# A change to a kernel

A Trainium2 kernel in Tile. Each change is traced through the code before it is run; then its result is given, and at the end why.

## The inputs

From the reference program:

~~~python
kernel_name = 'mk_recurrent_d2_jaxref_r4_5bc175'
~~~

The reference program's inputs, by name, type and shape:

~~~text
L0_attn_x: float32 [4, 1024, 256]
L0_attn_Wz: float32 [256, 256]
L0_attn_bz: float32 [256]
L0_attn_Wh: float32 [256, 256]
L0_attn_bh: float32 [256]
L0_ffn_gate_weight: float32 [16, 256]
L0_ffn_e_bias: float32 [16]
L0_ffn_gate_proj: float32 [16, 128, 256]
L0_ffn_up_proj: float32 [16, 128, 256]
L0_ffn_down_proj: float32 [16, 256, 128]
L1_attn_theta: float32 [16, 16]
L1_attn_W_c: float32 [256, 256]
L1_attn_b_c: float32 [256]
L1_ffn_router_w: float32 [16, 256]
L1_ffn_correction_bias: float32 [16]
L1_ffn_gate_w: float32 [16, 256, 64]
L1_ffn_up_w: float32 [16, 256, 64]
L1_ffn_down_w: float32 [16, 64, 256]
L1_ffn_shared_gate_w: float32 [512, 256]
L1_ffn_shared_up_w: float32 [512, 256]
L1_ffn_shared_down_w: float32 [256, 512]
~~~

## The kernel

This version passes the check below. Lines that stand in the diff are not repeated here, as marked.

~~~python
from contextlib import ExitStack
import concourse.bass as bass
import concourse.tile as tile
from concourse import mybir
# ... lines 5 to 10 stand in the diff
P = 128
B, S, D = 4, 1024, 256
NT = S // P
KC = D // P
# ... lines 15 to 21 stand in the diff
TWO_PI_ANY = (6.28125, 0.00193500518798828125, 3.0199159819567e-07)
INV_2PI = 0.15915494309189535
MAGIC = 12582912.0
HALF_PI = 1.5707963267948966
@with_exitstack
def two_layer_kernel(
    ctx: ExitStack,
    tc: tile.TileContext,
    x: bass.AP,
    wzh: bass.AP,
# ... lines 32 to 40 stand in the diff
    r1w: bass.AP,
    r1b: bass.AP,
    gu1w: bass.AP,
    d1w: bass.AP,
    gus1w: bass.AP,
    ds1w: bass.AP,
    out: bass.AP,
):
    nc = tc.nc
    const = ctx.enter_context(tc.tile_pool(name="const", bufs=1))
    wpool = ctx.enter_context(tc.tile_pool(name="wpool", bufs=1))
    xpool = ctx.enter_context(tc.tile_pool(name="xpool", bufs=1))
    work = ctx.enter_context(tc.tile_pool(name="work", bufs=2))
    small = ctx.enter_context(tc.tile_pool(name="small", bufs=2))
# ... lines 55 to 86 stand in the diff
    nc.sync.dma_start(out=wc_sb, in_=wc)
    bc_sb = const.tile([P, D], F32, tag="bc", name="bc_sb")
    nc.sync.dma_start(out=bc_sb, in_=bc.partition_broadcast(P))
    r1w_sb = const.tile([P, KC, E], F32, tag="r1w", name="r1w_sb")
    nc.sync.dma_start(out=r1w_sb, in_=r1w)
    r1b_sb = const.tile([P, E], F32, tag="r1b", name="r1b_sb")
    nc.sync.dma_start(out=r1b_sb, in_=r1b.partition_broadcast(P))
    ident = const.tile([P, P], F32, tag="ident", name="ident")
    make_identity(nc, ident)
    sel = const.tile([E, E // 2, 2, P // 2], F32, tag="sel", name="sel")
    nc.gpsimd.memset(sel, 0.0)
    nc.gpsimd.affine_select(
        out=sel,
        in_=sel,
        compare_op=ALU.not_equal,
        fill=1.0,
        base=0,
# ... lines 104 to 119 stand in the diff
        at = src
        for part in parts:
            nc.vector.scalar_tensor_tensor(dst, tmp, -part, at, ALU.mult, ALU.add)
            at = dst
        nc.vector.scalar_tensor_tensor(dst, dst, -1.0, dst, ALU.mult, ALU.max)
    cth_tmp = const.tile([P, KC], F32, tag="cth_tmp", name="cth_tmp")
# ... lines 126 to 154 stand in the diff
                for s in range(NS):
                    nc.tensor.transpose(tp[:, s * P : (s + 1) * P], xn[:, s, kc * P : (kc + 1) * P], ident)
                if kc == 0:
                    nc.vector.tensor_copy(xnT[:, kc, q * TB : (q + 1) * TB], tp)
                else:
# ... lines 160 to 176 stand in the diff
            eq.rearrange(flat), place.rearrange(flat), float(quota), eq.rearrange(flat), ALU.is_le, ALU.mult
        )
        nc.vector.tensor_tensor(gt, gt, eq, ALU.add)
        return gt
    def two_of_four(v, tag):
# ... lines 182 to 249 stand in the diff
        sg = work.tile([P, TB], F32, tag="sg", name="sg", bufs=4)
        nc.scalar.activation(sg, g, AF.Silu)
# ... lines 252 to 264 stand in the diff
                            ps,
                            lhsT=wzh_sb[:, kc, c0 : c0 + P],
                            rhs=xnT[:, kc, cols],
                            start=(kc == 0),
# ... lines 269 to 366 stand in the diff
                        lhsT=projT[:, kc, t * P : (t + 1) * P],
                        rhs=projT[:, kc, cols],
                        start=(kc == 0),
                        stop=(kc == KC - 1),
                    )
                es = work.tile([P, TB], F32, tag="act", name="es", bufs=4)
# ... lines 373 to 385 stand in the diff
                es = score(t)
                if last is not None:
# ... lines 388 to 422 stand in the diff
                u = slice(j * P, (j + 1) * P)
                return gate_up(s1_sb[:, 0, :, u], s1_sb[:, 1, :, u], xr)
            j -= NSH
            u = slice(j * P, (j + 1) * P)
            wide = bank("tp", 2)
            nc.tensor.matmul(
                wide,
                lhsT=sel[:, j].rearrange("k h i -> k (h i)"),
                rhs=combT[:, cols],
                start=True,
                stop=True,
            )
            h = gate_up(gu1_sb[:, 0, :, u], gu1_sb[:, 1, :, u], xr)
            nc.vector.tensor_tensor(h, h, wide, ALU.mult)
            return h
        def down(j, h):
            w = ds1_sb[:, j, :] if j < NSH else d1_sb[:, j - NSH, :]
            for kc in range(KC):
                nc.tensor.matmul(
                    yT[kc], lhsT=w[:, kc * P : (kc + 1) * P], rhs=h, start=(j == 0), stop=(j == NCH - 1)
                )
        last = None
        for j in range(NCH):
            h = hidden(j)
            if last is not None:
                down(*last)
            last = (j, h)
        down(*last)
        gT = []
        for kc in range(KC):
            g = work.tile([P, TB], F32, tag="sg", name="gT", bufs=4)
            nc.scalar.activation(g, yT[kc], AF.Silu)
            gT.append(g)
        for s0 in range(0, NS, 2):
            tp = bank("tp", 2)
            for s in (s0, s0 + 1):
                for kc in range(KC):
# ... lines 460 to 480 stand in the diff
    L0, L1 = "L0_ffn_", "L1_ffn_"
    gate0, up0, down0 = (i[L0 + n] for n in ("gate_proj", "up_proj", "down_proj"))
    by_channel = lambda w: w.transpose(1, 0, 2).reshape(D, -1)
    return {
        "x": i["L0_attn_x"],
        "wzh": _rows(np.concatenate([i["L0_attn_Wz"].T, i["L0_attn_Wh"].T], axis=1)),
# ... lines 487 to 495 stand in the diff
        "r1w": _rows(i[L1 + "router_w"].T),
        "r1b": i[L1 + "correction_bias"],
        "gu1w": np.stack([_rows(by_channel(i[L1 + n])) for n in ("gate_w", "up_w")], axis=1),
        "d1w": _rows(i[L1 + "down_w"].reshape(-1, D)),
        "gus1w": np.stack([_rows(i[L1 + n].T) for n in ("shared_gate_w", "shared_up_w")], axis=1),
        "ds1w": _rows(i[L1 + "shared_down_w"].T),
    }
def kernel(**inputs):
    import numpy as np
    import concourse.bacc as bacc
    from concourse.bass_utils import run_bass_kernel_spmd
    nc = bacc.Bacc("TRN2", target_bir_lowering=False, num_devices=1)
    arrays, args = {}, []
    for name, a in _laid_out({k: np.asarray(v) for k, v in inputs.items()}, np).items():
        a = np.ascontiguousarray(a)
        arrays[f"in_{name}_dram"] = a
        args.append(
            nc.dram_tensor(f"in_{name}_dram", a.shape, mybir.dt.from_np(a.dtype), kind="ExternalInput").ap()
        )
    args.append(nc.dram_tensor("out_dram", (B, S, D), F32, kind="ExternalOutput").ap())
    with tile.TileContext(nc) as tc:
        two_layer_kernel(tc, *args)
    r = run_bass_kernel_spmd(nc, [arrays], core_ids=[0])
    return r.results[0]["out_dram"]
~~~

## The check

Each version is built for the chip and then run in the instruction-level simulator with its race detector on. The run must end, and the outputs must be finite and agree with the reference within bounds. A version can fail by a data race, a semaphore race, a deadlock, NaN or inf, wrong values, a read of memory that it has not written, or a refusal by the build. The simulator fills memory that was never written with NaN and refuses most reads of bytes that still belong to an earlier tile. Tile gives a tile its slot at its first write; tiles of one tag take their slots in the order in which the code first writes them, while other ready work may be reordered; a deadlock over slots is found when the kernel is built.

## Change 1, to the kernel above

~~~diff
--- before.py
+++ after.py
@@ -5,6 +5,8 @@
 from concourse.masks import make_identity
 from concourse._compat import with_exitstack
 F32 = mybir.dt.float32
+F16 = mybir.dt.float16
+I32 = mybir.dt.int32
 AF = mybir.ActivationFunctionType
 ALU = mybir.AluOpType
 AX = mybir.AxisListType
@@ -15,7 +17,14 @@
 TB = 512
 NQ = S // TB
 NS = TB // P
+XB, RB, YB = 5, 3, 3
 E, G = 16, 4
+TOPK = 4
+GROUPS0 = ((0, 1), (2, 3))
+WE = 3 * D
+def slot_tiles(n):
+    most = n * TOPK // P + E - 1
+    return most + most % 2
 EPS = 1e-5
 BIG = 1e30
 TWO_PI_NORMED = (6.28125, 0.0019353071795864769)
@@ -32,9 +41,7 @@
     b_zh: bass.AP,
     r0w: bass.AP,
     r0b: bass.AP,
-    g0w: bass.AP,
-    u0w: bass.AP,
-    d0w: bass.AP,
+    w0: bass.AP,
     theta: bass.AP,
     wc: bass.AP,
     bc: bass.AP,
@@ -55,32 +62,21 @@
     psum = ctx.enter_context(tc.tile_pool(name="psum", bufs=2, space=bass.MemoryType.PSUM))
     def bank(tag, bufs):
         return psum.tile([P, 512], F32, tag=tag, name=tag, bufs=bufs)
-    xt = []
-    def load_x(b):
-        t = xpool.tile([P, NT, D], F32, tag=f"x{b}", name=f"x{b}")
-        xr = x[b].rearrange("(c p) d -> p c d", p=P)
-        for q in range(NQ):
-            nc.sync.dma_start(out=t[:, q * NS : (q + 1) * NS, :], in_=xr[:, q * NS : (q + 1) * NS, :])
-        xt.append(t)
-    load_x(0)
+    def halves(dram, b):
+        return dram[b].rearrange("(c p) d -> p c d", p=P)
+    def load_half(dram, b, q):
+        t = xpool.tile([P, NS, D], F32, tag="x", name="x_half", bufs=XB)
+        nc.sync.dma_start(out=t, in_=halves(dram, b)[:, q * NS : (q + 1) * NS, :])
+        return t
+    x1 = nc.dram_tensor("x1", (B, S, D), F32).ap()
+    r0w_sb = const.tile([P, KC, E], F32, tag="r0w", name="r0w_sb")
+    nc.sync.dma_start(out=r0w_sb, in_=r0w)
+    r0b_sb = const.tile([P, E], F32, tag="r0b", name="r0b_sb")
+    nc.sync.dma_start(out=r0b_sb, in_=r0b.partition_broadcast(P))
     wzh_sb = const.tile([P, KC, 2 * D], F32, tag="wzh", name="wzh_sb")
     nc.sync.dma_start(out=wzh_sb, in_=wzh)
     bzh_sb = const.tile([P, 2 * KC], F32, tag="bzh", name="bzh_sb")
     nc.sync.dma_start(out=bzh_sb, in_=b_zh)
-    r0w_sb = const.tile([P, KC, E], F32, tag="r0w", name="r0w_sb")
-    nc.sync.dma_start(out=r0w_sb, in_=r0w)
-    r0b_sb = const.tile([P, E], F32, tag="r0b", name="r0b_sb")
-    nc.sync.dma_start(out=r0b_sb, in_=r0b.partition_broadcast(P))
-    g0_sb = wpool.tile([P, KC, E * P], F32, tag="wa", name="g0_sb")
-    u0_sb = wpool.tile([P, KC, E * P], F32, tag="wb", name="u0_sb")
-    d0_sb = wpool.tile([P, E, D], F32, tag="wd", name="d0_sb")
-    for i in range(4):
-        cols = slice(i * 4 * P, (i + 1) * 4 * P)
-        nc.sync.dma_start(out=g0_sb[:, :, cols], in_=g0w[:, :, cols])
-        nc.sync.dma_start(out=u0_sb[:, :, cols], in_=u0w[:, :, cols])
-        nc.sync.dma_start(out=d0_sb[:, i * 4 : (i + 1) * 4, :], in_=d0w[:, i * 4 : (i + 1) * 4, :])
-    for b in range(1, B):
-        load_x(b)
     th_sb = const.tile([P, KC], F32, tag="theta", name="th_sb")
     nc.sync.dma_start(out=th_sb, in_=theta)
     wc_sb = const.tile([P, KC, D], F32, tag="wc", name="wc_sb")
@@ -104,16 +100,40 @@
         pattern=[[-2, E // 2], [-1, 2], [0, P // 2]],
         channel_multiplier=1,
     )
+    NG = max(len(g) for g in GROUPS0) * NT
     runs = {}
     for n in (G, E):
-        m = const.tile([P, NT, n], F32, tag=f"run{n}", name=f"run{n}")
+        m = const.tile([P, NG, n], F32, tag=f"run{n}", name=f"run{n}")
         nc.gpsimd.memset(m, 1.0)
         nc.gpsimd.memset(m[:, :, 0:1], 0.0)
         runs[n] = m
+    starts = {}
+    for n in sorted({len(g) * NT for g in GROUPS0}):
+        m = const.tile([P, E, n], F32, tag=f"start{n}", name=f"start{n}")
+        nc.gpsimd.memset(m, 1.0)
+        nc.gpsimd.memset(m[:, :, 0:1], 0.0)
+        starts[n] = m
+    ones = const.tile([P, P], F32, tag="ones", name="ones")
+    nc.gpsimd.memset(ones, 1.0)
+    before_ = const.tile([P, P], F32, tag="before", name="before_")
+    nc.gpsimd.memset(before_, 1.0)
+    nc.gpsimd.affine_select(
+        out=before_, in_=before_, compare_op=ALU.is_gt, fill=0.0, base=0, pattern=[[1, P]], channel_multiplier=-1
+    )
+    count1 = const.tile([P, P], F32, tag="count1", name="count1")
+    nc.gpsimd.iota(count1, [[1, P]], base=1, channel_multiplier=0, allow_small_or_imprecise_dtypes=True)
+    count0 = const.tile([P, slot_tiles(NG * P)], F32, tag="count0", name="count0")
+    nc.gpsimd.iota(
+        count0, [[1, slot_tiles(NG * P)]], base=0, channel_multiplier=0, allow_small_or_imprecise_dtypes=True
+    )
+    token = const.tile([P, NG], F32, tag="token", name="token")
+    nc.gpsimd.iota(token, [[P, NG]], base=-NG * P // 2, channel_multiplier=1, allow_small_or_imprecise_dtypes=True)
     half_pi = const.tile([P, 1], F32, tag="half_pi", name="half_pi")
     nc.gpsimd.memset(half_pi, HALF_PI)
-    nbz_sb = const.tile([P, KC], F32, tag="nbz", name="nbz_sb")
-    nc.vector.tensor_scalar(nbz_sb, bzh_sb[:, 0:KC], -1.0, None, ALU.mult)
+    hb_sb = const.tile([P, 2 * KC], F32, tag="hb", name="hb_sb")
+    nc.vector.tensor_scalar(hb_sb, bzh_sb, 0.5, None, ALU.mult)
+    b2_sb = const.tile([P, 2 * KC], F32, tag="b2", name="b2_sb")
+    nc.vector.tensor_scalar(b2_sb, bzh_sb, 2.0, None, ALU.mult)
     def cos_reduced(dst, src, tmp, parts):
         nc.vector.tensor_scalar(tmp, src, INV_2PI, MAGIC, ALU.mult, ALU.add)
         nc.vector.tensor_scalar(tmp, tmp, MAGIC, None, ALU.subtract)
@@ -126,29 +146,39 @@
     cth = const.tile([P, KC], F32, tag="cth", name="cth")
     cos_reduced(cth, th_sb, cth_tmp, TWO_PI_ANY)
     nc.scalar.activation(cth, cth, AF.Sin, bias=half_pi, scale=-1.0)
-    def norm_transposed(xb):
-        stats = small.tile([P, NT, 6], F32, tag="stats", name="stats")
-        mv = small.tile([P, NT, 2], F32, tag="mv", name="mv")
-        for c in range(NT):
-            nc.vector.bn_stats(stats[:, c, :], xb[:, c, :])
-            nc.vector.bn_aggr(mv[:, c, :], stats[:, c, :])
-        va = small.tile([P, NT], F32, tag="va", name="va")
+    def norms(halves_):
+        n = len(halves_) * NS
+        mv = small.tile([P, n, 2], F32, tag="mv", name="mv", bufs=1)
+        for i, t in enumerate(halves_):
+            stats = small.tile([P, NS, 6], F32, tag="stats", name="stats")
+            for c in range(NS):
+                nc.vector.bn_stats(stats[:, c, :], t[:, c, :])
+                nc.vector.bn_aggr(mv[:, i * NS + c, :], stats[:, c, :])
+        va = small.tile([P, n], F32, tag="va", name="va", bufs=1)
         nc.vector.tensor_scalar(va, mv[:, :, 1], EPS, None, ALU.add)
-        y = small.tile([P, NT], F32, tag="rstd", name="rstd")
+        y = small.tile([P, n], F32, tag="rstd", name="rstd")
         nc.scalar.activation(y, va, AF.Sqrt)
         nc.vector.reciprocal(y, y)
-        t = small.tile([P, NT], F32, tag="newton", name="newton")
+        t = small.tile([P, n], F32, tag="newton", name="newton", bufs=1)
         nc.vector.tensor_tensor(t, y, y, ALU.mult)
         nc.vector.tensor_tensor(t, t, va, ALU.mult)
         nc.vector.tensor_scalar(t, t, -0.5, 1.5, ALU.mult, ALU.add)
         nc.vector.tensor_tensor(y, y, t, ALU.mult)
-        xnT = work.tile([P, KC, S], F32, tag="xnT", name="xnT")
+        shift = small.tile([P, n], F32, tag="shift", name="shift")
+        nc.vector.scalar_tensor_tensor(shift, mv[:, :, 0], -1.0, y, ALU.mult, ALU.mult)
+        return [(shift[:, i * NS : (i + 1) * NS], y[:, i * NS : (i + 1) * NS]) for i in range(len(halves_))]
+    def norm_transposed(halves_, stat, keep=None):
+        xnT = work.tile([P, KC, S], F32, tag="xnT", name="xnT", bufs=2)
         for q in range(NQ):
-            xn = work.tile([P, NS, D], F32, tag="xn", name="xn")
+            xn = work.tile([P, NS, D], F32, tag="r", name="xn", bufs=RB)
+            shift, rstd = stat[q]
             for s in range(NS):
-                c = q * NS + s
-                nc.vector.tensor_scalar(
-                    xn[:, s, :], xb[:, c, :], mv[:, c, 0:1], y[:, c : c + 1], ALU.subtract, ALU.mult
+                nc.scalar.activation(
+                    xn[:, s, :], halves_[q][:, s, :], AF.Identity, bias=shift[:, s : s + 1], scale=rstd[:, s : s + 1]
+                )
+            if keep is not None:
+                nc.sync.dma_start(
+                    out=keep.rearrange("(c p) d -> p c d", p=P)[:, q * NS : (q + 1) * NS, :], in_=xn
                 )
             for kc in range(KC):
                 tp = bank("tp", 2)
@@ -160,17 +190,18 @@
                     nc.scalar.copy(xnT[:, kc, q * TB : (q + 1) * TB], tp)
         return xnT
     def chosen(v, least, quota, n):
-        shape = [P, NT, n]
+        nt = v.shape[1]
+        shape = [P, nt, n]
         flat = "p t n -> p (t n)"
-        gt = small.tile(shape, F32, tag=f"gt{n}", name=f"gt{n}")
+        gt = small.tile(shape, F32, tag=f"gt{n}", name=f"gt{n}", bufs=1)
         nc.vector.tensor_tensor(gt, v, least.to_broadcast(shape), ALU.is_gt)
-        eq = small.tile(shape, F32, tag=f"eq{n}", name=f"eq{n}")
+        eq = small.tile(shape, F32, tag=f"eq{n}", name=f"eq{n}", bufs=1)
         nc.vector.tensor_tensor(eq, v, least.to_broadcast(shape), ALU.is_equal)
-        above = small.tile([P, NT, 1], F32, tag="above", name="above")
+        above = small.tile([P, nt, 1], F32, tag="above", name="above", bufs=1)
         nc.vector.tensor_reduce(above, gt, AX.X, ALU.add)
-        place = small.tile(shape, F32, tag=f"place{n}", name=f"place{n}")
+        place = small.tile(shape, F32, tag=f"place{n}", name=f"place{n}", bufs=1)
         nc.vector.tensor_tensor_scan(
-            place.rearrange(flat), runs[n].rearrange(flat), eq.rearrange(flat), 0.0, ALU.mult, ALU.add
+            place.rearrange(flat), runs[n][:, 0:nt, :].rearrange(flat), eq.rearrange(flat), 0.0, ALU.mult, ALU.add
         )
         nc.vector.tensor_tensor(place, place, above.to_broadcast(shape), ALU.add)
         nc.vector.scalar_tensor_tensor(
@@ -182,68 +213,170 @@
         m = v.shape[1] // 4
         tt = nc.vector.tensor_tensor
         pair = v.rearrange("p (n two) -> p n two", two=2)
-        hi = small.tile([P, 2 * m], F32, tag=f"hi{tag}", name=f"hi{tag}")
-        lo = small.tile([P, 2 * m], F32, tag=f"lo{tag}", name=f"lo{tag}")
+        hi = small.tile([P, 2 * m], F32, tag=f"hi{tag}", name=f"hi{tag}", bufs=1)
+        lo = small.tile([P, 2 * m], F32, tag=f"lo{tag}", name=f"lo{tag}", bufs=1)
         tt(hi, pair[:, :, 0], pair[:, :, 1], ALU.max)
         tt(lo, pair[:, :, 0], pair[:, :, 1], ALU.min)
         hi2 = hi.rearrange("p (n two) -> p n two", two=2)
         lo2 = lo.rearrange("p (n two) -> p n two", two=2)
-        first = small.tile([P, m], F32, tag=f"first{tag}", name=f"first{tag}")
-        second = small.tile([P, m], F32, tag=f"second{tag}", name=f"second{tag}")
-        rest = small.tile([P, m], F32, tag=f"rest{tag}", name=f"rest{tag}")
+        first = small.tile([P, m], F32, tag=f"first{tag}", name=f"first{tag}", bufs=1)
+        second = small.tile([P, m], F32, tag=f"second{tag}", name=f"second{tag}", bufs=1)
+        rest = small.tile([P, m], F32, tag=f"rest{tag}", name=f"rest{tag}", bufs=1)
         tt(first, hi2[:, :, 0], hi2[:, :, 1], ALU.max)
         tt(second, hi2[:, :, 0], hi2[:, :, 1], ALU.min)
         tt(rest, lo2[:, :, 0], lo2[:, :, 1], ALU.max)
         tt(second, second, rest, ALU.max)
         return first, second
-    def route(xnT, rw, rb, masked_low):
-        shape = [P, NT, E]
+    def route(xnTs, rw, rb, masked_low):
+        nt = len(xnTs) * NT
+        shape = [P, nt, E]
         flat = "p t e -> p (t e)"
         lg = bank("tp", 2)
-        for c in range(NT):
-            for kc in range(KC):
-                nc.tensor.matmul(
-                    lg[:, c * E : (c + 1) * E],
-                    lhsT=xnT[:, kc, c * P : (c + 1) * P],
-                    rhs=rw[:, kc, :],
-                    start=(kc == 0),
-                    stop=(kc == KC - 1),
-                )
+        for i, xnT in enumerate(xnTs):
+            for c in range(NT):
+                at = (i * NT + c) * E
+                for kc in range(KC):
+                    nc.tensor.matmul(
+                        lg[:, at : at + E],
+                        lhsT=xnT[:, kc, c * P : (c + 1) * P],
+                        rhs=rw[:, kc, :],
+                        start=(kc == 0),
+                        stop=(kc == KC - 1),
+                    )
         sc = small.tile(shape, F32, tag="sc", name="sc")
-        nc.scalar.activation(sc.rearrange(flat), lg[:, 0 : NT * E], AF.Sigmoid)
-        sb = small.tile(shape, F32, tag="sb", name="sb")
+        nc.scalar.activation(sc.rearrange(flat), lg[:, 0 : nt * E], AF.Sigmoid)
+        sb = small.tile(shape, F32, tag="sb", name="sb", bufs=1)
         nc.vector.tensor_tensor(sb, sc, rb.unsqueeze(1).to_broadcast(shape), ALU.add)
         first, second = two_of_four(sb.rearrange(flat), "e")
-        gs = small.tile([P, NT, G], F32, tag="gs", name="gs")
+        gs = small.tile([P, nt, G], F32, tag="gs", name="gs", bufs=1)
         gflat = "p t g -> p (t g)"
         nc.vector.tensor_tensor(gs.rearrange(gflat), first, second, ALU.add)
         _, least = two_of_four(gs.rearrange(gflat), "g")
         gm = chosen(gs, least.unsqueeze(2), 2, G)
-        four = [P, NT, G, E // G]
+        four = [P, nt, G, E // G]
         grouped = "p t (g k) -> p t g k"
         nc.vector.tensor_tensor(
             sb.rearrange(grouped, g=G), sb.rearrange(grouped, g=G), gm.unsqueeze(3).to_broadcast(four), ALU.mult
         )
         if masked_low:
-            pen = small.tile([P, NT, G], F32, tag="pen", name="pen")
+            pen = small.tile([P, nt, G], F32, tag="pen", name="pen", bufs=1)
             nc.vector.tensor_scalar(pen, gm, BIG, -BIG, ALU.mult, ALU.add)
             nc.vector.tensor_tensor(
                 sb.rearrange(grouped, g=G), sb.rearrange(grouped, g=G), pen.unsqueeze(3).to_broadcast(four), ALU.add
             )
-        top = small.tile([P, NT, 8], F32, tag="top", name="top")
-        for c in range(NT):
+        top = small.tile([P, nt, 8], F32, tag="top", name="top", bufs=1)
+        for c in range(nt):
             nc.vector.max(top[:, c, :], sb[:, c, :])
         em = chosen(sb, top[:, :, 3:4], 4, E)
-        comb = small.tile(shape, F32, tag="comb", name="comb", bufs=3)
-        nc.vector.tensor_tensor(comb, sc, em, ALU.mult)
-        den = small.tile([P, NT, 1], F32, tag="cden", name="cden")
+        nc.vector.tensor_tensor(sc, sc, em, ALU.mult)
+        return em, sc
+    def normalized(comb):
+        nt = comb.shape[1]
+        den = small.tile([P, nt, 1], F32, tag="cden", name="cden", bufs=1)
         nc.vector.tensor_reduce(den, comb, AX.X, ALU.add)
         nc.vector.tensor_scalar(den, den, 1e-20, None, ALU.add)
         nc.vector.reciprocal(den, den)
-        nc.vector.tensor_tensor(comb, comb, den.to_broadcast(shape), ALU.mult)
+        nc.vector.tensor_tensor(comb, comb, den.to_broadcast([P, nt, E]), ALU.mult)
         return comb
+    def places(em, g):
+        nt = em.shape[1]
+        ns = slot_tiles(nt * P)
+        shape = [P, nt, E]
+        flat = "p t e -> p (t e)"
+        inside = bank("tp", 2)
+        nc.tensor.matmul(inside[:, 0 : nt * E], lhsT=before_, rhs=em.rearrange(flat), start=True, stop=True)
+        total = bank("tp", 2)
+        nc.tensor.matmul(total[:, 0 : nt * E], lhsT=ones, rhs=em.rearrange(flat), start=True, stop=True)
+        in_tile = total[:, 0 : nt * E].rearrange("p (t e) -> p t e", e=E)
+        tot = small.tile([P, E, nt], F32, tag=f"eq{E}", name="tot", bufs=1)
+        nc.vector.tensor_copy(tot.rearrange("p e t -> p t e"), in_tile)
+        upto = small.tile([P, E, nt], F32, tag=f"place{E}", name="upto", bufs=1)
+        nc.vector.tensor_tensor_scan(
+            upto.rearrange("p e t -> p (e t)"),
+            starts[nt].rearrange("p e t -> p (e t)"),
+            tot.rearrange("p e t -> p (e t)"),
+            0.0,
+            ALU.mult,
+            ALU.add,
+        )
+        tiles = small.tile([P, E], F32, tag="tiles", name="tiles", bufs=1)
+        nc.vector.tensor_scalar(tiles, upto[:, :, nt - 1], 1.0 / P, 0.5 - 0.5 / P, ALU.mult, ALU.add)
+        nc.vector.tensor_scalar(tiles, tiles, MAGIC, None, ALU.add)
+        nc.vector.tensor_scalar(tiles, tiles, MAGIC, None, ALU.subtract)
+        last = small.tile([P, E], F32, tag=f"last{g}", name="last", bufs=1)
+        nc.vector.tensor_tensor_scan(last, ones[:, 0:E], tiles, 0.0, ALU.mult, ALU.add)
+        base = small.tile([P, E, 1], F32, tag="base", name="base", bufs=1)
+        nc.vector.tensor_tensor(base[:, :, 0], last, tiles, ALU.subtract)
+        nc.vector.tensor_scalar(base, base, float(P), 1.0, ALU.mult, ALU.add)
+        nc.vector.tensor_tensor(upto, upto, tot, ALU.subtract)
+        nc.vector.tensor_tensor(upto, upto, base.to_broadcast([P, E, nt]), ALU.add)
+        pos = small.tile(shape, F32, tag=f"pos{g}", name="pos", bufs=1)
+        nc.vector.tensor_tensor(
+            pos, inside[:, 0 : nt * E].rearrange("p (t e) -> p t e", e=E), upto.rearrange("p e t -> p t e"), ALU.add
+        )
+        nc.vector.tensor_tensor(pos, pos, em, ALU.mult)
+        top = small.tile([P, nt, 8], F32, tag=f"slot{g}", name="slot", bufs=1)
+        for c in range(nt):
+            nc.vector.max(top[:, c, :], pos[:, c, :])
+        ptile = small.tile([P, nt, TOPK], F32, tag="ptile", name="ptile", bufs=1)
+        nc.vector.tensor_scalar(ptile, top[:, :, 0:TOPK], 1.0 / P, -0.5 - 0.5 / P, ALU.mult, ALU.add)
+        nc.vector.tensor_scalar(ptile, ptile, MAGIC, None, ALU.add)
+        nc.vector.tensor_scalar(ptile, ptile, MAGIC, None, ALU.subtract)
+        pin = small.tile([P, nt, TOPK], F32, tag="pin", name="pin", bufs=1)
+        nc.vector.scalar_tensor_tensor(pin, ptile, -float(P), top[:, :, 0:TOPK], ALU.mult, ALU.add)
+        lst = bank("tp", 2)
+        for c in range(nt):
+            for k in range(TOPK):
+                at = small.tile([P, P], F16, tag="at", name="at", bufs=4)
+                nc.gpsimd.tensor_scalar(at, count1, pin[:, c, k : k + 1], None, ALU.is_equal)
+                who = small.tile([P, ns], F16, tag="who", name="who", bufs=4)
+                nc.vector.tensor_scalar(
+                    who, count0[:, 0:ns], ptile[:, c, k : k + 1], token[:, c : c + 1], ALU.is_equal, ALU.mult
+                )
+                nc.tensor.matmul(
+                    lst[:, 0:ns],
+                    lhsT=at,
+                    rhs=who,
+                    start=(c == 0 and k == 0),
+                    stop=(c == nt - 1 and k == TOPK - 1),
+                )
+        who_in = small.tile([P, ns], I32, tag=f"who_in{g}", name="who_in", bufs=1)
+        nc.vector.tensor_scalar(who_in, lst[:, 0:ns], float(NG * P // 2), None, ALU.add)
+        nc.vector.tensor_scalar(who_in, who_in, float(nt * P - 1), None, ALU.min)
+        slot = small.tile([P, nt, TOPK], I32, tag=f"slot_i{g}", name="slot_i", bufs=1)
+        nc.vector.tensor_scalar(slot, top[:, :, 0:TOPK], -1.0, None, ALU.add)
+        of_tile = small.tile([1, ns], I32, tag=f"of_tile{g}", name="of_tile", bufs=1)
+        expert = small.tile([1, ns, 1], F32, tag="expert", name="expert", bufs=1)
+        for t in range(0, ns, 32):
+            n = min(32, ns - t)
+            done = small.tile([1, n, E], F32, tag="hit", name="done", bufs=1)
+            nc.vector.tensor_tensor(
+                done,
+                last[0:1, :].unsqueeze(1).to_broadcast([1, n, E]),
+                count0[0:1, t : t + n].unsqueeze(2).to_broadcast([1, n, E]),
+                ALU.is_le,
+            )
+            nc.vector.tensor_reduce(expert[:, t : t + n, :], done, AX.X, ALU.add)
+        nc.vector.tensor_scalar(of_tile, expert[:, :, 0], float(E - 1), float(WE), ALU.min, ALU.mult)
+        return who_in, slot, top, pos, of_tile
+    def weights_by_slot(comb, top, pos, g):
+        nt = comb.shape[1]
+        w = small.tile([P, nt, TOPK], F32, tag=f"wk{g}", name="wk", bufs=1)
+        for i in range(0, nt, NT):
+            ts = slice(i, i + NT)
+            shape = [P, NT, TOPK, E]
+            hit = small.tile(shape, F32, tag="hit", name="hit", bufs=1)
+            nc.vector.tensor_tensor(
+                hit,
+                pos[:, ts, :].unsqueeze(2).to_broadcast(shape),
+                top[:, ts, 0:TOPK].unsqueeze(3).to_broadcast(shape),
+                ALU.is_equal,
+            )
+            nc.vector.tensor_tensor(hit, hit, comb[:, ts, :].unsqueeze(2).to_broadcast(shape), ALU.mult)
+            nc.vector.tensor_reduce(w[:, ts, :].unsqueeze(3), hit, AX.X, ALU.add)
+        return w
     def gate_up(wg, wu, xr):
-        g, u = bank("mm", 4), bank("mm", 4)
+        g, u = bank("mm", 2), bank("gu", 2)
         for ps, w in ((g, wg), (u, wu)):
             for kc in range(KC):
                 nc.tensor.matmul(ps, lhsT=w[:, kc, :], rhs=xr[:, kc, :], start=(kc == 0), stop=(kc == KC - 1))
@@ -252,13 +385,16 @@
         h = work.tile([P, TB], F32, tag="act", name="act", bufs=4)
         nc.vector.tensor_tensor(h, sg, u, ALU.mult)
         return h
-    def prep0(b):
-        xnT = norm_transposed(xt[b])
-        hT = work.tile([P, KC, S], F32, tag="big_a", name="hT", bufs=3)
+    rows_in = [nc.dram_tensor(f"rows_in{g}", (len(s) * S, D), F32).ap() for g, s in enumerate(GROUPS0)]
+    rows_out = [
+        nc.dram_tensor(f"rows_out{g}", (slot_tiles(len(s) * S) * P, D), F32).ap() for g, s in enumerate(GROUPS0)
+    ]
+    def gru(xnT):
+        hT = work.tile([P, KC, S], F32, tag="big_a", name="hT", bufs=2)
         for q in range(NQ):
             cols = slice(q * TB, (q + 1) * TB)
             for c in range(KC):
-                pk, pp = bank("mm", 4), bank("mm", 4)
+                pk, pp = bank("mm", 2), bank("mm", 2)
                 for ps, c0 in ((pk, c * P), (pp, D + c * P)):
                     for kc in range(KC):
                         nc.tensor.matmul(
@@ -269,98 +405,215 @@
                             stop=(kc == KC - 1),
                         )
                 w = work.tile([P, 4, TB], F32, tag="big_b", name="gru")
-                z, co, sp, rl = (w[:, i, :] for i in range(4))
-                bh = bzh_sb[:, KC + c : KC + c + 1]
-                nc.scalar.activation(z, pk, AF.Sigmoid, bias=bzh_sb[:, c : c + 1])
-                nc.scalar.activation(co, pk, AF.Sigmoid, bias=nbz_sb[:, c : c + 1], scale=-1.0)
-                nc.scalar.activation(sp, pp, AF.Sigmoid, bias=bh)
-                nc.vector.tensor_scalar(rl, pp, bh, 0.0, ALU.add, ALU.max)
-                nc.vector.scalar_tensor_tensor(sp, sp, 0.5, rl, ALU.min, ALU.add)
-                nc.vector.tensor_tensor(z, z, sp, ALU.mult)
-                before = 0.5 if q == 0 else hT[:, c, q * TB - 1 : q * TB]
-                nc.vector.tensor_tensor_scan(hT[:, c, cols], co, z, before, ALU.mult, ALU.add)
-        comb = route(xnT, r0w_sb, r0b_sb, False)
-        return xnT, hT, comb
-    def ffn0(b, q, xnT, hT, comb):
-        xr = xnT[:, :, q * TB : (q + 1) * TB]
-        y = work.tile([P, NS, D], F32, tag="y", name="y", bufs=3)
-        def down(e, h):
+                tz, co, tg, rl = (w[:, i, :] for i in range(4))
+                nc.scalar.activation(tz, pk, AF.Tanh, bias=hb_sb[:, c : c + 1], scale=0.5)
+                nc.scalar.activation(tg, pp, AF.Tanh, bias=hb_sb[:, KC + c : KC + c + 1], scale=0.5)
+                nc.scalar.activation(rl, pp, AF.Relu, bias=b2_sb[:, KC + c : KC + c + 1], scale=2.0)
+                nc.vector.tensor_scalar(co, tz, -0.5, 0.5, ALU.mult, ALU.add)
+                nc.vector.tensor_scalar(tz, tz, 0.5, 0.5, ALU.mult, ALU.add)
+                nc.vector.scalar_tensor_tensor(tg, tg, 0.0, rl, ALU.min, ALU.add)
+                nc.vector.scalar_tensor_tensor(tg, tg, 1.0, tz, ALU.add, ALU.mult)
+                before = 1.0 if q == 0 else hT[:, c, q * TB - 1 : q * TB]
+                nc.vector.tensor_tensor_scan(hT[:, c, cols], co, tg, before, ALU.mult, ALU.add)
+        return hT
+    def experts0(g, who_in, of_tile):
+        ns = who_in.shape[1]
+        offsets = {}
+        def fetch(j):
+            xs = work.tile([P, 2, D], F32, tag="sg", name="xs", bufs=4)
+            for i in range(2):
+                nc.gpsimd.indirect_dma_start(
+                    out=xs[:, i, :],
+                    out_offset=None,
+                    in_=rows_in[g],
+                    in_offset=bass.IndirectOffsetOnAxis(ap=who_in[:, 2 * j + i : 2 * j + i + 1], axis=0),
+                )
+            return xs
+        def turn(xs):
+            tp = bank("tp", 2)
+            for i in range(2):
+                for kc in range(KC):
+                    at = (i * KC + kc) * P
+                    nc.tensor.transpose(tp[:, at : at + P], xs[:, i, kc * P : (kc + 1) * P], ident)
+            xT = work.tile([P, 2, KC, P], F32, tag="xT", name="xT")
+            nc.scalar.copy(xT.rearrange("p i k t -> p (i k t)"), tp)
+            return xT
+        def offset(t):
+            if t not in offsets:
+                n = min(8, ns - t)
+                _, values = nc.values_load_multi_w_load_instructions(
+                    of_tile[0:1, t : t + n],
+                    engines=[mybir.EngineType.PE],
+                    min_val=0,
+                    max_val=(E - 1) * WE,
+                    skip_runtime_bounds_check_because="the kernel holds it to the last expert's",
+                )
+                for i, v in enumerate(values):
+                    offsets[t + i] = v
+            return offsets[t]
+        def hidden(j, xT):
+            ps = bank("gu", 2)
+            for i in range(2):
+                off = offset(2 * j + i)
+                for kc in range(KC):
+                    nc.tensor.matmul(
+                        ps[:, i * D : (i + 1) * D],
+                        lhsT=xT[:, i, kc, :],
+                        rhs=w0_sb[:, bass.ds(off + kc * D, D)],
+                        start=(kc == 0),
+                        stop=(kc == KC - 1),
+                    )
+            gu = ps.rearrange("p (i w h) -> p i w h", i=2, w=2)
+            sg = work.tile([P, 2, P], F32, tag="sg0", name="sg0")
+            nc.scalar.activation(sg, gu[:, :, 0, :], AF.Silu)
+            h = work.tile([P, 2, P], F32, tag="h0", name="h0")
+            nc.vector.tensor_tensor(h, sg, gu[:, :, 1, :], ALU.mult)
+            return h
+        def turn_hidden(h):
+            tp = bank("tp", 2)
+            for i in range(2):
+                nc.tensor.transpose(tp[:, i * P : (i + 1) * P], h[:, i, :], ident)
+            hT = work.tile([P, 2, P], F32, tag="hT0", name="hT0")
+            nc.vector.tensor_copy(hT.rearrange("p i t -> p (i t)"), tp[:, 0 : 2 * P])
+            return hT
+        def down(j, hT):
+            ps = bank("acc", 2)
+            for i in range(2):
+                nc.tensor.matmul(
+                    ps[:, i * D : (i + 1) * D],
+                    lhsT=hT[:, i, :],
+                    rhs=w0_sb[:, bass.ds(offset(2 * j + i) + 2 * D, D)],
+                    start=True,
+                    stop=True,
+                )
+            o = work.tile([P, 2, D], F32, tag="act", name="o", bufs=4)
+            flat = o.rearrange("p i d -> p (i d)")
+            if j % 2:
+                nc.vector.tensor_copy(flat, ps)
+            else:
+                nc.scalar.copy(flat, ps)
+            at = rows_out[g].rearrange("(n p) d -> p n d", p=P)
+            nc.sync.dma_start(out=at[:, 2 * j : 2 * j + 2, :], in_=o)
+        n = ns // 2
+        xs, xT, h, hT = {}, {}, {}, {}
+        for j in range(-2, n + 1):
+            if j + 2 < n:
+                xs[j + 2] = fetch(j + 2)
+                xT[j + 2] = turn(xs.pop(j + 2))
+            if 0 <= j + 1 < n:
+                h[j + 1] = hidden(j + 1, xT.pop(j + 1))
+            if 0 <= j < n:
+                hT[j] = turn_hidden(h.pop(j))
+            if 0 <= j - 1:
+                down(j - 1, hT.pop(j - 1))
+    def gated0(g, i, b, hT, slot, w):
+        for q in range(NQ):
+            xs = load_half(x, b, q)
+            y = work.tile([P, NS, D], F32, tag="y", name="y", bufs=YB)
             for s in range(NS):
-                if s % 2 == 0:
-                    ps = bank("acc", 2)
-                o = ps[:, (s % 2) * D : (s % 2 + 1) * D]
-                nc.tensor.matmul(o, lhsT=h[:, s * P : (s + 1) * P], rhs=d0_sb[:, e, :], start=True, stop=True)
-                w = comb[:, q * NS + s, e : e + 1]
-                if e == 0:
-                    nc.vector.tensor_scalar(y[:, s, :], o, w, None, ALU.mult)
-                else:
-                    nc.vector.scalar_tensor_tensor(y[:, s, :], o, w, y[:, s, :], ALU.mult, ALU.add)
-        last = None
-        for e in range(E):
-            cols = slice(e * P, (e + 1) * P)
-            h = gate_up(g0_sb[:, :, cols], u0_sb[:, :, cols], xr)
-            if last is not None:
-                down(*last)
-            last = (e, h)
-        down(*last)
-        nc.scalar.activation(y, y, AF.Silu)
-        for s0 in range(0, NS, 2):
-            tp = bank("tp", 2)
-            for s in (s0, s0 + 1):
-                c = q * NS + s
-                for kc in range(KC):
-                    at = (s - s0) * D + kc * P
-                    nc.tensor.transpose(tp[:, at : at + P], hT[:, kc, c * P : (c + 1) * P], ident)
-            yg = y[:, s0 : s0 + 2, :]
-            xs = xt[b][:, q * NS + s0 : q * NS + s0 + 2, :]
-            nc.vector.tensor_tensor(yg, yg, tp.rearrange("p (s d) -> p s d", d=D), ALU.mult)
-            nc.vector.tensor_tensor(xs, xs, yg, ALU.add)
-    now = prep0(0)
-    for b in range(B):
-        ahead = prep0(b + 1) if b + 1 < B else None
-        for q in range(NQ):
-            ffn0(b, q, *now)
-        now = ahead
-    gu1_sb = wpool.tile([P, 2, KC, E * 64], F32, tag="wa", name="gu1_sb")
+                c = i * NT + q * NS + s
+                r = work.tile([P, TOPK, D], F32, tag="r", name="r", bufs=RB)
+                for k in range(TOPK):
+                    nc.gpsimd.indirect_dma_start(
+                        out=r[:, k, :],
+                        out_offset=None,
+                        in_=rows_out[g],
+                        in_offset=bass.IndirectOffsetOnAxis(ap=slot[:, c, k : k + 1], axis=0),
+                    )
+                nc.vector.tensor_scalar(y[:, s, :], r[:, 0, :], w[:, c, 0:1], None, ALU.mult)
+                for k in range(1, TOPK):
+                    nc.vector.scalar_tensor_tensor(
+                        y[:, s, :], r[:, k, :], w[:, c, k : k + 1], y[:, s, :], ALU.mult, ALU.add
+                    )
+            nc.scalar.activation(y, y, AF.Silu)
+            for s0 in range(0, NS, 2):
+                tp = bank("tp", 2)
+                for s in (s0, s0 + 1):
+                    c = q * NS + s
+                    for kc in range(KC):
+                        at = (s - s0) * D + kc * P
+                        nc.tensor.transpose(tp[:, at : at + P], hT[:, kc, c * P : (c + 1) * P], ident)
+                yg = y[:, s0 : s0 + 2, :]
+                nc.vector.scalar_tensor_tensor(
+                    yg, yg, 0.5, tp.rearrange("p (s d) -> p s d", d=D), ALU.mult, ALU.mult
+                )
+                nc.vector.tensor_tensor(xs[:, s0 : s0 + 2, :], xs[:, s0 : s0 + 2, :], yg, ALU.add)
+            nc.sync.dma_start(out=halves(x1, b)[:, q * NS : (q + 1) * NS, :], in_=xs)
+    def prep0(g):
+        hs = {b: [load_half(x, b, q) for q in range(NQ)] for b in GROUPS0[g]}
+        stat = norms([t for b in GROUPS0[g] for t in hs[b]])
+        xnTs = [
+            norm_transposed(hs[b], stat[i * NQ : (i + 1) * NQ], rows_in[g][i * S : (i + 1) * S, :])
+            for i, b in enumerate(GROUPS0[g])
+        ]
+        em, comb = route(xnTs, r0w_sb, r0b_sb, False)
+        who_in, slot, top, pos, of_tile = places(em, g)
+        w = weights_by_slot(normalized(comb), top, pos, g)
+        return xnTs, who_in, slot, w, of_tile
+    xnTs, *routed0 = prep0(0)
+    w0_sb = wpool.tile([P, E * WE], F32, tag="w", name="w0_sb")
+    for i in range(4):
+        cols = slice(i * 4 * WE, (i + 1) * 4 * WE)
+        nc.sync.dma_start(out=w0_sb[:, cols], in_=w0[:, cols])
+    hTs = [gru(t) for t in xnTs]
+    experts0(0, routed0[0], routed0[3])
+    xnTs, *routed1 = prep0(1)
+    for i, b in enumerate(GROUPS0[0]):
+        gated0(0, i, b, hTs[i], routed0[1], routed0[2])
+    experts0(1, routed1[0], routed1[3])
+    hTs = [gru(t) for t in xnTs]
+    for i, b in enumerate(GROUPS0[1]):
+        gated0(1, i, b, hTs[i], routed1[1], routed1[2])
+    w1_sb = wpool.tile([P, 9216], F32, tag="w", name="w1_sb")
+    gu1_sb = w1_sb[:, 0:4096].rearrange("p (w k n) -> p w k n", w=2, k=KC)
     nc.sync.dma_start(out=gu1_sb, in_=gu1w)
-    d1_sb = wpool.tile([P, E // 2, D], F32, tag="wd", name="d1_sb")
+    d1_sb = w1_sb[:, 4096:6144].rearrange("p (j d) -> p j d", d=D)
     nc.sync.dma_start(out=d1_sb, in_=d1w)
-    s1_sb = wpool.tile([P, 3, KC, 512], F32, tag="wb", name="s1_sb")
+    s1_sb = w1_sb[:, 6144:9216].rearrange("p (w k n) -> p w k n", w=3, k=KC)
     nc.sync.dma_start(out=s1_sb[:, 0:2], in_=gus1w)
     ds1_sb = s1_sb[:, 2].rearrange("p k (a d) -> p (k a) d", d=D)
     nc.sync.dma_start(out=ds1_sb, in_=ds1w)
     def prep1(b):
-        xnT = norm_transposed(xt[b])
-        k = work.tile([P, KC, S], F32, tag="big_b", name="k")
-        projT = work.tile([P, KC, S], F32, tag="big_a", name="projT", bufs=3)
-        cos_reduced(projT, xnT, k, TWO_PI_NORMED)
-        nc.scalar.activation(projT, projT, AF.Sin, bias=half_pi, scale=-1.0)
-        for kc in range(KC):
-            nc.vector.tensor_scalar(projT[:, kc, :], projT[:, kc, :], cth[:, kc : kc + 1], None, ALU.mult)
-        proj = work.tile([P, NT, D], F32, tag="big_b", name="proj")
+        hs = [load_half(x1, b, q) for q in range(NQ)]
+        xnT = norm_transposed(hs, norms(hs))
+        projT = work.tile([P, KC, S], F32, tag="big_a", name="projT", bufs=2)
+        for q in range(NQ):
+            cols = slice(q * TB, (q + 1) * TB)
+            k = work.tile([P, KC, TB], F32, tag="r", name="k", bufs=RB)
+            pq = projT[:, :, cols]
+            cos_reduced(pq, xnT[:, :, cols], k, TWO_PI_NORMED)
+            nc.scalar.activation(pq, pq, AF.Sin, bias=half_pi, scale=-1.0)
+            for kc in range(KC):
+                nc.vector.tensor_scalar(projT[:, kc, cols], projT[:, kc, cols], cth[:, kc : kc + 1], None, ALU.mult)
+        val = work.tile([P, NT, D], F32, tag="big_b", name="val")
         for c in range(0, NT, 2):
-            tp = bank("tp", 2)
+            ps = bank("tp", 2)
             for i in range(2):
                 for kc in range(KC):
-                    at = i * D + kc * P
-                    nc.tensor.transpose(tp[:, at : at + P], projT[:, kc, (c + i) * P : (c + i + 1) * P], ident)
-            nc.scalar.copy(proj[:, c : c + 2, :].rearrange("p c d -> p (c d)"), tp)
-        comb = route(xnT, r1w_sb, r1b_sb, True)
-        combT = small.tile([E, S], F32, tag="combT", name="combT")
+                    nc.tensor.matmul(
+                        ps[:, i * D : (i + 1) * D],
+                        lhsT=projT[:, kc, (c + i) * P : (c + i + 1) * P],
+                        rhs=wc_sb[:, kc, :],
+                        start=(kc == 0),
+                        stop=(kc == KC - 1),
+                    )
+            nc.scalar.copy(val[:, c : c + 2, :].rearrange("p c d -> p (c d)"), ps)
+        comb = normalized(route([xnT], r1w_sb, r1b_sb, True)[1])
+        combT = small.tile([E, S], F32, tag="combT", name="combT", bufs=1)
         for q in range(NQ):
             tp = bank("tp", 2)
             for s in range(NS):
                 nc.tensor.transpose(tp[0:E, s * P : (s + 1) * P], comb[:, q * NS + s, :], ident)
             nc.vector.tensor_copy(combT[:, q * TB : (q + 1) * TB], tp[0:E, :])
-        return xnT, projT, proj, combT
-    def attend(projT, proj):
-        oT = work.tile([P, KC, S], F32, tag="big_a", name="oT", bufs=3)
+        return xnT, projT, val, combT
+    def attend(projT, val):
         den = small.tile([P, NT, NQ], F32, tag="den", name="den")
+        blocks = []
         for q in range(NQ):
             cols = slice(q * TB, (q + 1) * TB)
-            av = [bank("acc", 2) for _ in range(KC)]
+            av = [bank("acc", 2) for _ in range(NS // 2)]
             def score(t):
-                ps = bank("mm", 4)
+                ps = bank("mm", 2)
                 for kc in range(KC):
                     nc.tensor.matmul(
                         ps,
@@ -373,13 +626,14 @@
                 nc.scalar.activation(es, ps, AF.Exp, scale=0.25, accum_out=den[:, t, q : q + 1])
                 return es
             def gather(t, es):
-                for kc in range(KC):
+                for s in range(NS):
                     nc.tensor.matmul(
-                        av[kc],
-                        lhsT=proj[:, t, kc * P : (kc + 1) * P],
-                        rhs=es,
-                        start=(t == 0),
+                        av[s // 2][:, (s % 2) * D : (s % 2 + 1) * D],
+                        lhsT=es[:, s * P : (s + 1) * P],
+                        rhs=val[:, t, :],
+                        start=(t == 0 and s % 2 == 0),
                         stop=(t == NT - 1),
+                        skip_group_check=True,
                     )
             last = None
             for t in range(NT):
@@ -388,35 +642,29 @@
                     gather(*last)
                 last = (t, es)
             gather(*last)
-            nc.vector.tensor_copy(oT[:, 0, cols], av[0])
-            nc.scalar.copy(oT[:, 1, cols], av[1])
+            sv = work.tile([P, NS, D], F32, tag="y", name="sv", bufs=YB)
+            for s in range(0, NS, 2):
+                to = sv[:, s : s + 2, :].rearrange("p s d -> p (s d)")
+                if s == 0:
+                    nc.vector.tensor_copy(to, av[s // 2])
+                else:
+                    nc.scalar.copy(to, av[s // 2])
+            blocks.append(sv)
         rden = small.tile([P, NT], F32, tag="rden", name="rden")
         nc.vector.tensor_tensor(rden, den[:, :, 0], den[:, :, 1], ALU.add)
         nc.vector.reciprocal(rden, rden)
-        blocks = []
         for q in range(NQ):
-            sv = work.tile([P, NS, D], F32, tag="y", name="sv", bufs=3)
             for s in range(NS):
+                sv = blocks[q][:, s, :]
                 c = q * NS + s
-                if s % 2 == 0:
-                    ps = bank("tp", 2)
-                o = ps[:, (s % 2) * D : (s % 2 + 1) * D]
-                for kc in range(KC):
-                    nc.tensor.matmul(
-                        o,
-                        lhsT=oT[:, kc, c * P : (c + 1) * P],
-                        rhs=wc_sb[:, kc, :],
-                        start=(kc == 0),
-                        stop=(kc == KC - 1),
-                    )
-                nc.vector.scalar_tensor_tensor(sv[:, s, :], o, rden[:, c : c + 1], bc_sb, ALU.mult, ALU.add)
-            blocks.append(sv)
+                nc.vector.scalar_tensor_tensor(sv, sv, rden[:, c : c + 1], bc_sb, ALU.mult, ALU.add)
         return blocks
     NSH = 512 // P
     NCH = NSH + E // 2
     def ffn1(b, q, xnT, combT, sv):
         cols = slice(q * TB, (q + 1) * TB)
         xr = xnT[:, :, cols]
+        xs = load_half(x1, b, q)
         yT = [bank("acc", 2) for _ in range(KC)]
         def hidden(j):
             if j < NSH:
@@ -460,21 +708,17 @@
                     at = (s - s0) * D + kc * P
                     nc.tensor.transpose(tp[:, at : at + P], gT[kc][:, s * P : (s + 1) * P], ident)
             ss = sv[:, s0 : s0 + 2, :]
-            xs = xt[b][:, q * NS + s0 : q * NS + s0 + 2, :]
             nc.vector.tensor_tensor(ss, ss, tp.rearrange("p (s d) -> p s d", d=D), ALU.mult)
-            nc.vector.tensor_tensor(xs, xs, ss, ALU.add)
-        nc.sync.dma_start(
-            out=out[b].rearrange("(c p) d -> p c d", p=P)[:, q * NS : (q + 1) * NS, :],
-            in_=xt[b][:, q * NS : (q + 1) * NS, :],
-        )
+            nc.vector.tensor_tensor(xs[:, s0 : s0 + 2, :], xs[:, s0 : s0 + 2, :], ss, ALU.add)
+        nc.sync.dma_start(out=halves(out, b)[:, q * NS : (q + 1) * NS, :], in_=xs)
     now = prep1(0)
     for b in range(B):
-        xnT, projT, proj, combT = now
-        blocks = attend(projT, proj)
-        ahead = prep1(b + 1) if b + 1 < B else None
+        xnT, projT, val, combT = now
+        blocks = attend(projT, val)
         for q in range(NQ):
             ffn1(b, q, xnT, combT, blocks[q])
-        now = ahead
+            if q == 0 and b + 1 < B:
+                now = prep1(b + 1)
 def _rows(a):
     return a.reshape(-1, P, *a.shape[1:]).swapaxes(0, 1)
 def _laid_out(i, np):
@@ -487,9 +731,17 @@
         "b_zh": np.concatenate([i["L0_attn_bz"].reshape(KC, P), i["L0_attn_bh"].reshape(KC, P)]).T,
         "r0w": _rows(i[L0 + "gate_weight"].T),
         "r0b": i[L0 + "e_bias"],
-        "g0w": _rows(gate0.transpose(2, 0, 1).reshape(D, -1)),
-        "u0w": _rows(up0.transpose(2, 0, 1).reshape(D, -1)),
-        "d0w": down0.transpose(2, 0, 1),
+        "w0": np.concatenate(
+            [
+                w
+                for e in range(E)
+                for w in (
+                    *(np.concatenate([gate0[e].T[k], up0[e].T[k]], axis=1) for k in (slice(0, P), slice(P, D))),
+                    down0[e].T,
+                )
+            ],
+            axis=1,
+        ),
         "theta": i["L1_attn_theta"].reshape(KC, P).T,
         "wc": _rows(i["L1_attn_W_c"].T),
         "bc": i["L1_attn_b_c"],
~~~

### Trace

**Step 1. Hunks, in the diff's order.**
- Constants: F16, I32, `XB, RB, YB = 5, 3, 3`, `TOPK`, `GROUPS0`, `WE = 768`, `slot_tiles`.
- Arguments: `w0` replaces three weights.
- Loads: `load_half` on tag `x` (5 slots); DRAM scratch `x1`.
- Constants in SBUF: `starts`, `ones`, `before_`, `count1`, `count0`, `token`, `hb_sb`, `b2_sb`.
- `norms`, `norm_transposed`: ScalarE normalisation, tag `r`, optional store to DRAM.
- `chosen`, `two_of_four`, `route`: variable `nt`, many tags cut to `bufs=1`.
- New `places`, `weights_by_slot`; `gate_up` takes PSUM tags `mm` and `gu`.
- `gru` with Tanh; `experts0`, `gated0`, `prep0`; DRAM `rows_in`, `rows_out`.
- Layer 1 weights in one `w1_sb`; `prep1` forms `val`; `combT` gets `bufs=1`.
- `attend` multiplies by `val`; `ffn1` loads its own half; the last loop calls `prep1(b + 1)` between the two `ffn1` calls.
- Host layout of `w0`.

**Step 2. Does memory fit?** PSUM: `tp`, `mm`, `gu`, `acc`, two each, make 8 banks. SBUF bytes per partition, with small tiles rounded to 32:
- const: 16,608 (`wzh` and `sel` 4,096 each, `wc` 2,048, the rest small).
- wpool: 12,288 × 4 = 49,152. xpool: 5 × 4,096 = 20,480.
- work: `xnT` 16,384, `r` 12,288, `big_a` 16,384, `big_b` 16,384, `sg` 8,192, `act` 8,192, `xT` 4,096, the three 1,024-byte pairs 6,144, `y` 12,288; sum 100,352.
- small: 25,344, of which `combT` is 4,096.

The total is 211,936. The Trainium skill's SBUF page leaves about 208 KiB, 212,992 bytes, after the descriptor scratch. It fits by about 1 KiB on the printed tiles.

**Step 3. Are slot positions right?** `before_` keeps 1 where column minus partition is positive, so `inside` counts earlier tokens of the tile. `starts` is 0 at t = 0, so the scan restarts per expert. `tiles` rounds: count 0 gives 0.496 → 0; 1 gives 0.504 → 1; 128 gives 1.496 → 1; 129 gives 1.504 → 2. At most 79 tiles are used, and `slot_tiles(2048)` is 80. `ptile`: position 1 gives -0.496 → 0, position 128 gives 0.496 → 0; `pin` runs 1 to 128, matching `count1`'s base of 1.

**Step 4. Are fp16 token numbers exact, and empty slots safe?** `token` spans -1024 to 1023, exact in fp16. Each slot receives one term. An unfilled slot sums to 0 and becomes row 1024, a written row of `rows_in`. `down` writes all 40 pairs of `rows_out`, so no gathered row is unwritten. Closed by `float(NG * P // 2)` and `range(-2, n + 1)`.

**Step 5. Experts.** Per expert the host gives 256 gate/up columns for k = 0, 256 for k = 1, then 256 down columns; `off + kc * D` and `+ 2 * D` hit these, ending at 12,288. Pipeline at j = -2: fetch 0, turn 0. At j = -1: turn 1, hidden 0. At j = 0: turn 2 needs the slot of `xT[0]`, whose reader `hidden(0)` is earlier in code. `h0` and `hT0` likewise hold two each. At j = 40: only `down(39)`. No cycle here. The register loader's internals and Tile's tracking of raw DRAM tensors are not printed.

**Step 6. GRU.** tanh halves: `tz` becomes sigmoid, `co` its complement. min(tanh, 0) + 2·relu + 1 is twice the old candidate; the start 1.0 is twice 0.5, and `gated0` multiplies by 0.5. Values agree.

**Step 7. Attention's shared bank.** `start=(t == 0 and s % 2 == 0)` clears the bank's bits once; the odd half's first matmul finds clear bits and overwrites. This is the disjoint-column idiom of the Trainium skill's PSUM page. At t = 7 both halves have accumulated eight terms.

**Step 8. Layer 0 tags across groups.** The second group's `xnT` tiles wait for `gru` of the first, which is earlier in code. `gru` of group 1 comes after `gated0` of group 0, which frees `big_a`. No old reader stands behind a new writer.

**Step 9. Layer 1 tags across batches.** The last loop for b = 0 runs `attend`, `ffn1(0, 0)`, `now = prep1(1)`, `ffn1(0, 1)`. Which values does `ffn1(0, 1)` use? `xnT, projT, val, combT = now` was unpacked at the loop's head, so it uses batch 0's.
- `xnT`: two slots; batch 0's stays, batch 1 takes the other.
- `projT`, `val`: last read in `attend`, earlier.
- `x`: `ffn1` one, `prep1` two, `ffn1` one; five slots suffice.
- `combT`: `small.tile([E, S], F32, tag="combT", name="combT", bufs=1)`. Batch 0's is still to be read by `ffn1(0, 1)` through `rhs=combT[:, cols]`, cols 512 to 1023, for j = 4 to 11.

So batch 1's first `nc.vector.tensor_copy(combT[:, ...], tp[0:E, :])` must wait for readers that stand later in code. Can reordering rescue it by running `ffn1(0, 1)` first?

**Step 10. Follow the readers.** Each reader is `nc.tensor.matmul(wide, ..., rhs=combT[:, cols], ...)` with `wide = bank("tp", 2)`. It needs a `tp` slot. First writes within a tag keep code order, and `prep1(1)`'s `tp` tiles precede these `wide` tiles. The last two of them are in the `combT` loop:
- q = 0: four transposes fill one `tp`; its release needs the copy into the new `combT`.
- q = 1: four transposes fill the other `tp`; its release needs the copy into the same tile.

Both copies need the only `combT` slot. That slot is released when batch 0's `wide` matmuls for q = 1 have run. The first of those needs a `tp` slot, but both belong to the two waiting tiles, or are due to them before any `wide`. The cycle is: new `combT` → old readers → `wide` slot → `tp` release → copies into new `combT`. Reordering other ready work cannot break it, because `wide` may not overtake the two earlier `tp` tiles. It does not depend on data or timing.

**Step 11. Remaining places.** `y` holds two `sv` of batch 0 with three slots, and `prep1` takes none. `w1_sb` reuses the slot of `w0_sb` after `experts0(1)`, earlier in code. These close.

**Step 12. Weighing.** The slot cycle over `combT` and `tp` at b = 0 is certain on every schedule and would be found at the build, before any simulation. The narrow SBUF margin and the unseen register loader are the only rivals for an earlier failure; a race on the DRAM scratch could show only in a run. The forecast is a deadlock.

Verdict before the run: it deadlocks (chance of passing: 5 in 100).

### Result

The version deadlocked.

~~~text
DeadlockException: Deadlock detected!
Tile x_half_7500 (needed by I-7501, InstDMACopy from kernel.py::69) is waiting for a slot of tag 'x' of pool 'xpool' (bufs=5); all of that tag's slots are held by x_half_6189, x_half_6546, x_half_6950, x_half_7307, x_half_7498.
Tile combT_6176 (needed by I-6182, InstTensorCopy from kernel.py::607) is waiting for a slot of tag 'combT' (without tag= or offset=, a tile's tag is its name) of pool 'small' (bufs=1); all of that tag's slots are held by combT_5606.
Tile tp_6239 (needed by I-6240, InstMatmult from kernel.py::676) is waiting for a slot of tag 'tp' (without tag= or offset=, a tile's tag is its name) of pool 'psum' (bufs=2); all of that tag's slots are held by tp_6177, tp_6183.
Tile act_6309 (needed by I-6310, InstTensorTensor from kernel.py::386) is waiting for a slot of tag 'act' (without tag= or offset=, a tile's tag is its name) of pool 'work' (bufs=4); all of that tag's slots are held by act_6249, act_6264, act_6279, act_6294.
Tile gu_6332 (needed by I-6335, InstMatmult from kernel.py::382) is waiting for a slot of tag 'gu' (without tag= or offset=, a tile's tag is its name) of pool 'psum' (bufs=2); all of that tag's slots are held by gu_6302, gu_6317.
Tile mm_6397 (needed by I-6398, InstMatmult from kernel.py::618) is waiting for a slot of tag 'mm' (without tag= or offset=, a tile's tag is its name) of pool 'psum' (bufs=2); all of that tag's slots are held by mm_6383, mm_6388.
If the tiles on a line above must be live at the same time, raise bufs= for their tag or give some of them another tag.
  line 768, in kernel: with tile.TileContext(nc) as tc:
~~~

## Trying a fix

Steps 9 and 10 found it: `combT_6176` waits for the one slot, held by `combT_5606`, while `tp_6177` and `tp_6183` block `tp_6239`. Both `combT` tiles must be live together; by step 2 another 4,096 bytes would not fit, so an existing three-slot tag must hold them.

~~~diff
--- before.py
+++ after.py
@@ -600,5 +600,5 @@
             nc.scalar.copy(val[:, c : c + 2, :].rearrange("p c d -> p (c d)"), ps)
         comb = normalized(route([xnT], r1w_sb, r1b_sb, True)[1])
-        combT = small.tile([E, S], F32, tag="combT", name="combT", bufs=1)
+        combT = work.tile([E, S], F32, tag="r", name="combT", bufs=RB)
         for q in range(NQ):
             tp = bank("tp", 2)
~~~

Tag `r` has three slots of 4,096 bytes. With batch 0's `combT` in one, each `xn` and `k` of `prep1(1)` ends before the new `combT`, so two slots serve them and the new tile never waits for a later reader. The copies then release `tp`, and `small` shrinks by 4,096 bytes. The five `x` slots drain once `ffn1(0, 1)` runs. The remaining risk is a fault in the run that the build deadlock hid, in the DRAM scratch or the register loads. Chance of passing: 80 in 100.

The patched version passed the check.

The run confirms that the build no longer deadlocks and the outputs agree; the patched version was not run on a chip. The patch cures the fault and keeps `prep1(b + 1)` between the two `ffn1` calls. It gives up slack in tag `r`: a live `combT` leaves `xn` and `k` two slots. The cause's "must hold them" is too strong: tag `x`, five slots of 4,096 bytes, is another likely home, untested.

## Why change 1 failed

The deciding rule comes from the check's text: tiles of one tag get their slots in first-write order, so `wide` cannot overtake the earlier `tp` tiles. In the passing kernel `prep1(b + 1)` stood before both `ffn1` calls, so the write preceded those reads there too, but `combT` took the pool's two slots, and both batches' tiles fitted.

On a chip. The build stops while the instructions are being ordered, so no program exists and nothing reaches a chip.

The trace in hindsight. Steps 9 and 10 decided it. The recount of step 2 gives 211,936 bytes again. The patched version needs 4,096 fewer, 207,840, since `combT` leaves `small` and tag `r` does not grow, so its pass does not test the narrow margin of step 2. Step 5 left the register loader and the tracking of raw DRAM tensors open as unprinted. The repair does not touch that code and passed, so the simulator has no objection there. Step 12's rival faults did not appear.

To carry over. When a software-pipelined call moves between a tile's readers, or that tile's tag loses slots, check whether the next tile's first write waits on readers that stand later in the code. If it does, check whether those readers need slots of any tag, here `tp` in PSUM, that are held by, or due first to, tiles whose release waits on that write.
